# A change to a kernel

A Trainium2 kernel in Tile for eight cores. Each change is traced through the code before it is run; then its result is given, and at the end why.

## The reference

~~~python
import numpy as np
import jax
import jax.numpy as jnp
def _softmax(x, axis=-1):
    return jax.nn.softmax(x, axis=axis)
def _gelu(x):
    return jax.nn.gelu(x, approximate=True)
def _silu(x):
    return jax.nn.silu(x)
def _sigmoid(x):
    return jax.nn.sigmoid(x)
def _layernorm(x, axis=-1, eps=1e-05):
    m = jnp.mean(x, axis=axis, keepdims=True)
    v = jnp.var(x, axis=axis, keepdims=True)
    return (x - m) / jnp.sqrt(v + eps)
def _scatter_add(tgt, idx, src, axis=0):
    return tgt.at[idx].add(src)
def _segment_sum(src, seg, n):
    return jax.ops.segment_sum(src, seg, n)
kernel_name = 'mk_metaformer_d1_conv_nhwc256_r4_10b186'
def setup_float32(seed: int=0):
    np.random.seed(seed)
    _w = jnp.asarray
    def _rec_inputs():
        import jax
        import jax.numpy as jnp
        _gk = jax.random.key(0)
        x = -0.000125 + 0.9999 * jax.random.normal(jax.random.fold_in(_gk, 1), (32, 16, 16, 64), jnp.float32)
        return x
    x = _rec_inputs()
    def _L0_conv_setup():
        import jax, jax.numpy as jnp
        import numpy as np
        from jax import lax
        HEADS, DK, DV, WSZ = (8, 32, 32, 8)
        SCALE = DK ** (-0.5)
        def _conv(t, w):
            return lax.conv_general_dilated(t, w, (1, 1), 'SAME', dimension_numbers=('NHWC', 'HWIO', 'NHWC'))
        key = jax.random.key(0)
        ks = jax.random.split(key, 8)
        B, H, W, C = (32, 16, 16, 64)
        s1 = 1.0 / np.sqrt(C)
        s3 = 1.0 / np.sqrt(9 * C)
        return {'x': jax.random.normal(ks[0], (B, H, W, C), jnp.float32), 'w_q': jax.random.normal(ks[1], (1, 1, C, DK * HEADS), jnp.float32) * s1, 'w_k': jax.random.normal(ks[2], (1, 1, C, DK * HEADS), jnp.float32) * s1, 'w_v': jax.random.normal(ks[3], (1, 1, C, DV * HEADS), jnp.float32) * s1, 'w_local': jax.random.normal(ks[4], (3, 3, DV * HEADS, DV * HEADS), jnp.float32) * s3, 'b_local': jnp.zeros((DV * HEADS,), jnp.float32), 'w_out': jax.random.normal(ks[5], (1, 1, DV * HEADS, C), jnp.float32) * s1, 'b_out': jnp.zeros((C,), jnp.float32)}
    _L0_conv_all = _L0_conv_setup()
    _L0_conv_in = {k: v for k, v in _L0_conv_all.items() if k in ('w_q', 'w_k', 'w_v', 'w_local', 'b_local', 'w_out', 'b_out')}
    del _L0_conv_all
    def _L0_ffn_setup():
        import jax, jax.numpy as jnp
        import numpy as np
        TOP_K = 2
        key = jax.random.key(0)
        ks = jax.random.split(key, 4)
        B, L, D, H, E = (8, 1024, 64, 256, 8)
        s = 0.02
        return {'x': jax.random.normal(ks[0], (B, L, D), jnp.float32), 'Wg': jax.random.normal(ks[1], (D, E), jnp.float32) * s, 'bg': jnp.zeros((E,), jnp.float32), 'W1': jax.random.normal(ks[2], (E, D, H), jnp.float32) * s, 'b1': jnp.zeros((E, H), jnp.float32), 'W2': jax.random.normal(ks[3], (E, H, D), jnp.float32) * s, 'b2': jnp.zeros((E, D), jnp.float32)}
    _L0_ffn_all = _L0_ffn_setup()
    _L0_ffn_in = {k: v for k, v in _L0_ffn_all.items() if k in ('Wg', 'bg', 'W1', 'b1', 'W2', 'b2')}
    del _L0_ffn_all
    return {'x': x, 'L0_conv_w_q': _L0_conv_in['w_q'], 'L0_conv_w_k': _L0_conv_in['w_k'], 'L0_conv_w_v': _L0_conv_in['w_v'], 'L0_conv_w_local': _L0_conv_in['w_local'], 'L0_conv_b_local': _L0_conv_in['b_local'], 'L0_conv_w_out': _L0_conv_in['w_out'], 'L0_conv_b_out': _L0_conv_in['b_out'], 'L0_ffn_Wg': _L0_ffn_in['Wg'], 'L0_ffn_bg': _L0_ffn_in['bg'], 'L0_ffn_W1': _L0_ffn_in['W1'], 'L0_ffn_b1': _L0_ffn_in['b1'], 'L0_ffn_W2': _L0_ffn_in['W2'], 'L0_ffn_b2': _L0_ffn_in['b2']}
def reference_float32(x, L0_conv_w_q, L0_conv_w_k, L0_conv_w_v, L0_conv_w_local, L0_conv_b_local, L0_conv_w_out, L0_conv_b_out, L0_ffn_Wg, L0_ffn_bg, L0_ffn_W1, L0_ffn_b1, L0_ffn_W2, L0_ffn_b2):
    import jax
    import jax.numpy as jnp
    def _L0_conv_ref(x, w_q, w_k, w_v, w_local, b_local, w_out, b_out):
        import jax, jax.numpy as jnp
        import numpy as np
        from jax import lax
        HEADS, DK, DV, WSZ = (8, 32, 32, 8)
        SCALE = DK ** (-0.5)
        def _conv(t, w):
            return lax.conv_general_dilated(t, w, (1, 1), 'SAME', dimension_numbers=('NHWC', 'HWIO', 'NHWC'))
        B, H, W, C = x.shape
        nx, ny = (H // WSZ, W // WSZ)
        q = _conv(x, w_q)
        k = _conv(x, w_k)
        v = _conv(x, w_v)
        local_out = _conv(v, w_local) + b_local
        def to_windows(t, d):
            t = t.reshape(B, nx, WSZ, ny, WSZ, HEADS, d)
            return t.transpose(0, 1, 3, 5, 2, 4, 6).reshape(B * nx * ny, HEADS, WSZ * WSZ, d)
        qw, kw, vw = (to_windows(q, DK), to_windows(k, DK), to_windows(v, DV))
        dots = jnp.einsum('bhid,bhjd->bhij', qw, kw) * SCALE
        attn = jax.nn.softmax(dots, axis=-1)
        out = jnp.einsum('bhij,bhjd->bhid', attn, vw)
        out = out.reshape(B, nx, ny, HEADS, WSZ, WSZ, DV)
        out = out.transpose(0, 1, 4, 2, 5, 3, 6).reshape(B, H, W, HEADS * DV)
        out = out + local_out
        out = _conv(out, w_out) + b_out
        return out
    def _L0_ffn_ref(x, Wg, bg, W1, b1, W2, b2):
        import jax, jax.numpy as jnp
        import numpy as np
        TOP_K = 2
        B, L, D = x.shape
        E = W1.shape[0]
        xf = x.reshape(-1, D)
        gate_logits = xf @ Wg + bg
        top_w, top_i = jax.lax.top_k(gate_logits, TOP_K)
        top_w = jax.nn.softmax(top_w, axis=-1)
        w_dense = jnp.sum(jax.nn.one_hot(top_i, E, dtype=xf.dtype) * top_w[..., None], axis=1)
        out = jnp.zeros_like(xf)
        for e in range(E):
            h = jax.nn.gelu(xf @ W1[e] + b1[e], approximate=False)
            out = out + w_dense[:, e:e + 1] * (h @ W2[e] + b2[e])
        return out.reshape(B, L, D)
    def _gn(v, G=32, eps=1e-05):
        B_, H_, W_, C_ = v.shape
        g = v.reshape(B_, H_, W_, G, C_ // G)
        m = jnp.mean(g, axis=(1, 2, 4), keepdims=True)
        s = jnp.var(g, axis=(1, 2, 4), keepdims=True)
        return ((g - m) / jnp.sqrt(s + eps)).reshape(v.shape)
    def _ln_c(v, eps=1e-06):
        m = jnp.mean(v, axis=-1, keepdims=True)
        s = jnp.var(v, axis=-1, keepdims=True)
        return (v - m) / jnp.sqrt(s + eps)
    def _ln_t(v, eps=1e-05):
        m = jnp.mean(v, axis=-1, keepdims=True)
        s = jnp.var(v, axis=-1, keepdims=True)
        return (v - m) / jnp.sqrt(s + eps)
    def _to_tokens(v):
        B_, H_, W_, C_ = v.shape
        return v.reshape(B_, H_ * W_, C_)
    def _from_tokens(t, like):
        return t.reshape(like.shape)
    x = x + _L0_conv_ref(_ln_c(x), L0_conv_w_q, L0_conv_w_k, L0_conv_w_v, L0_conv_w_local, L0_conv_b_local, L0_conv_w_out, L0_conv_b_out)
    t = _to_tokens(x)
    t = t + _L0_ffn_ref(_ln_t(t), L0_ffn_Wg, L0_ffn_bg, L0_ffn_W1, L0_ffn_b1, L0_ffn_W2, L0_ffn_b2)
    x = _from_tokens(t, x)
    return x
_drawn_inputs = setup_float32
def setup_float32(seed=0):
    import zlib
    import numpy as np
    out = dict(_drawn_inputs(seed))
    spreads = {'L0_conv_b_local': (0.0, 0.1),
     'L0_conv_b_out': (0.0, 0.34),
     'L0_ffn_bg': (0.0, 0.654),
     'L0_ffn_b1': (0.0, 0.8),
     'L0_ffn_b2': (0.0, 0.492)}
    factors = {'L0_ffn_Wg': 3.725, 'L0_ffn_W1': 8.0, 'L0_ffn_W2': 8.0}
    for name, (base, spread) in spreads.items():
        noise = np.random.default_rng([zlib.crc32(name.encode()), seed]).standard_normal(out[name].shape)
        drawn = base * np.exp(spread * noise) if base else spread * noise
        out[name] = jnp.asarray(drawn.astype(out[name].dtype))
    for name, factor in factors.items():
        out[name] = (out[name] * factor).astype(out[name].dtype)
    return out
def setup_inputs():
    return {k: jnp.asarray(v).astype(jnp.bfloat16) for k, v in setup_float32(0).items()}
def reference(**inputs):
    out = reference_float32(**{k: v.astype(jnp.float32) for k, v in inputs.items()})
    return jax.tree.map(lambda v: v.astype(jnp.bfloat16), out)
~~~

## The kernel

This version passes the check below.

~~~python
from concourse import mybir
from concourse.libnrt import (
    PhysicalAddress,
    get_dma_mask_from_physical,
    logical_to_physical_core_id,
)
F32, BF, FH = mybir.dt.float32, mybir.dt.bfloat16, mybir.dt.float16
AF, ALU, AX = mybir.ActivationFunctionType, mybir.AluOpType, mybir.AxisListType
PHYS = lambda k, node=0: logical_to_physical_core_id(k, node, trn_type="TRN2")
def input_shard_spec():
    return {"x": (("core_a", "core_b", "hbm"), None, None, None)}
def send_to_root(tc, cc, sem, recv, slot_of, src, first):
    total = sum(
        bin(get_dma_mask_from_physical(PHYS(r), PHYS(0))).count("1") for r in range(1, 8)
    )
    for arm in tc.SwitchCoreId([mybir.EngineType.Pool], n=512):
        r = arm.logical % 8
        if r == 0:
            if first:
                cc.wait_entry_barrier(synchronizes=[recv])
            cc.wait_inc(sem, total, acquire=[recv])
            continue
        root = PHYS(arm.logical - r, arm.node_id_4)
        pa = PhysicalAddress.from_phys(root, node_id=arm.node_id_4)
        cc.remote_dma(
            slot_of(r), src, remote_sem=sem, pid=pa.pnc, routing_id=pa.rid,
            dma_engine_mask=get_dma_mask_from_physical(arm.pa.phys, root),
        )
def kernel(tc, ins, outs):
    from contextlib import ExitStack
    with ExitStack() as es:
        es.enter_context(tc.manual_schedule())
        build(tc, ins, outs, es)
def build(tc, ins, outs, es):
    nc = tc.nc
    V, S, G, T = nc.vector, nc.scalar, nc.gpsimd, nc.tensor
    flat = lambda a: a.rearrange("b h w c -> (b h w) c")
    xv = flat(ins["x"][:, :, :, :]).rearrange("(h p t) c -> h p t c", h=2, t=4)
    ov = flat(outs[0][:, :, :, :]).rearrange("(r h p t) c -> h p r (t c)", r=8, h=2, t=4)
    cp = es.enter_context(tc.tile_pool(name="const", bufs=1))
    wk = es.enter_context(tc.tile_pool(name="work", bufs=2))
    sm = es.enter_context(tc.tile_pool(name="small", bufs=4))
    pb = es.enter_context(tc.psum_pool(name="pbig", bufs=1))
    med = lambda i, shape, dt=F32: pb.tile(shape, dt, name=f"med{i}", tag=f"med{i}")
    big = lambda i: pb.tile([128, 2, 512], F32, name=f"big{i}", tag=f"big{i}")
    x = [cp.tile([128, 4, 64], BF, name=f"x{h}") for h in range(2)]
    nc.sync.dma_start(out=x[0][:], in_=xv[0])
    nc.scalar.dma_start(out=x[1][:], in_=xv[1])
    wq = cp.tile([64, 256], BF, name="wq")
    wk_ = cp.tile([128, 256], BF, name="wk_")
    wv = cp.tile([64, 256], BF, name="wv")
    sq = lambda k: ins[k][:, :, :, :].rearrange("a b i o -> (a b i) o")
    nc.sync.dma_start(out=wq[:], in_=sq("L0_conv_w_q"))
    nc.scalar.dma_start(out=wk_[64:128, :], in_=sq("L0_conv_w_k"))
    nc.sync.dma_start(out=wv[:], in_=sq("L0_conv_w_v"))
    wl = cp.tile([128, 2, 9, 256], BF, name="wl")
    wlv = ins["L0_conv_w_local"][:, :, :, :].rearrange("a b (k i) o -> k i (a b) o", k=2)
    for k in range(2):
        nc.sync.dma_start(out=wl[:, k], in_=wlv[k])
    wo = cp.tile([128, 2, 64], BF, name="wo")
    nc.sync.dma_start(out=wo[:], in_=sq("L0_conv_w_out").rearrange("(g p) o -> p g o", p=128))
    wop = cp.tile([128, 2, 64], BF, name="wop")
    wopv = sq("L0_conv_w_out").rearrange("(g s q) o -> g q s o", g=2, s=2)
    for g in range(2):
        nc.sync.dma_start(out=wop[64 * g:64 * g + 64], in_=wopv[g])
    w1 = cp.tile([128, 8, 256], BF, name="w1")
    nc.sync.dma_start(out=w1[0:64], in_=ins["L0_ffn_W1"][:, :, :].rearrange("e d h -> d e h"))
    wg = cp.tile([65, 8], BF, name="wg")
    nc.sync.dma_start(out=wg[0:64], in_=ins["L0_ffn_Wg"][:, :])
    w2 = cp.tile([128, 8, 2, 64], BF, name="w2")
    nc.sync.dma_start(out=w2[:], in_=ins["L0_ffn_W2"][:, :, :].rearrange("e (k p) d -> p (e k) d", p=128))
    bl = cp.tile([128, 2], BF, name="bl")
    bo = cp.tile([1, 64], BF, name="bo")
    b2r = cp.tile([32, 64], BF, name="b2r")
    idb = cp.tile([128, 128], BF, name="idb")
    G.memset(idb[:], 1.0)
    G.affine_select(out=idb[:], in_=idb[:], pattern=[[-1, 128]], compare_op=ALU.is_equal,
                    fill=0.0, base=0, channel_multiplier=1)
    mhalf = cp.tile([128, 4], F32, name="mhalf")
    G.memset(mhalf[:], -0.5)
    xpad = cp.tile([128, 4, 18, 18], FH, name="xpad")
    G.memset(xpad[:], 0.0)
    wrm = cp.tile([128, 512], BF, name="wrm")
    V.memset(wrm[:], 0.0)
    ones = cp.tile([128, 128], FH, name="ones")
    V.memset(ones[:], 1.0)
    vs = [cp.tile([128, 4, 8, 33], FH, name=f"vs{h}") for h in range(2)]
    for h in range(2):
        V.memset(vs[h][:, :, :, 32:33], 1.0)
    recv = [cp.tile([128, 7, 256], BF, name=f"recv{h}") for h in range(2)]
    V.memset(recv[0][:], 0.0)
    idh = cp.tile([128, 128], FH, name="idh")
    V.tensor_copy(idh[:], idb[:])
    S.copy(recv[1][:], wrm[:, 0:256].unsqueeze(1).broadcast_to([128, 7, 256]))
    selc = cp.tile([128, 2, 8], F32, name="selc")
    selk = cp.tile([128, 8, 64], BF, name="selk")
    wc = cp.tile([128, 2, 3, 64], FH, name="wc")
    xa = [cp.tile([128, 512], FH, name=f"xa{h}") for h in range(2)]
    def spin(ps, n, cols=512):
        for _ in range(n):
            T.matmul(out=ps, lhsT=wrm[:, 0:128], rhs=wrm[:, 0:cols], start=True, stop=True, skip_group_check=True)
    xc, xn = {}, {}
    def norm_stats(key, src, eps):
        st = sm.tile([128, 4, 6], F32, name="st")
        mv = sm.tile([128, 4, 2], F32, name="mv")
        rstd = sm.tile([128, 4], F32, name="rstd")
        for t in range(4):
            V.bn_stats(out=st[:, t], in_=src[:, t])
        for t in range(4):
            V.bn_aggr(out=mv[:, t], in_=st[:, t])
        V.tensor_scalar(out=rstd[:], in0=mv[:, :, 1], scalar1=eps, scalar2=None, op0=ALU.add)
        G.tensor_tensor(out=rstd[:], in0=rstd[:], in1=mhalf[:], op=ALU.pow)
        c = wk.tile([128, 4, 64], F32, name="xc")
        V.tensor_tensor(out=c[:], in0=src[:], in1=mv[:, :, 0:1].broadcast_to([128, 4, 64]), op=ALU.subtract)
        xc[key] = c, rstd
    def norm_apply(key):
        c, rstd = xc[key]
        n = wk.tile([128, 4, 64], FH, name="xn")
        V.tensor_tensor(out=n[:], in0=c[:], in1=rstd[:].unsqueeze(2).broadcast_to([128, 4, 64]), op=ALU.mult)
        xn[key] = n
    wvT = cp.tile([128, 2, 64], BF, name="wvT")
    aT = cp.tile([128, 2, 9, 64], FH, name="aT")
    def fold_wv(slot):
        pv = med(slot, [128, 2, 64], BF)
        for k in range(2):
            T.transpose(out=pv[:, k], in_=wv[:, 128 * k:128 * k + 128], identity=idb[0:64, 0:64])
        S.copy(wvT[:], pv[:])
    pas = {}
    def fold_a(slot, part, warm=0):
        pa = pas[part] = med(slot, [128, 8, 64])
        spin(pa[:].rearrange("p u c -> p (u c)"), warm)
        for u in range(8 * part, min(18, 8 * part + 8)):
            oh, tap = divmod(u, 9)
            for k in range(2):
                T.matmul(out=pa[:, u % 8], lhsT=wl[:, k, tap, 128 * oh:128 * oh + 128],
                         rhs=wvT[:, k], start=k == 0, stop=k == 1, skip_group_check=True)
    def fold_ae(part, copy):
        lo, hi = 8 * part, min(18, 8 * part + 8)
        copy(aT[:].rearrange("p o k c -> p (o k) c")[:, lo:hi], pas[part][:, 0:hi - lo])
    def fold_b(slot):
        pw = pas["b"] = med(slot, [128, 2, 3, 64])
        for tap in range(9):
            dr, dc = divmod(tap, 3)
            dst = pw[0:64, 0, dc] if dr == 0 else pw[64:128, dr - 1, dc]
            for oh in range(2):
                T.matmul(out=dst, lhsT=aT[:, oh, tap], rhs=wo[:, oh], start=oh == 0, stop=oh == 1)
    def fold_be(copy):
        copy(wc[64:128], pas["b"][64:128])
        copy(wc[0:64, 0], pas["b"][0:64, 0])
    blb = cp.tile([128, 2, 128], BF, name="blb")
    qs = [cp.tile([128, 2, 512], FH, name=f"qs{h}") for h in range(2)]
    ks = [cp.tile([128, 2, 512], FH, name=f"ks{h}") for h in range(2)]
    xw = [cp.tile([128, 512], FH, name=f"xw{h}") for h in range(2)]
    def transposes(slot, h, copy):
        px = med(slot, [128, 4, 128], FH)
        for t in range(4):
            T.transpose(out=px[0:64, t], in_=xn[h][:, t], identity=idh[:])
            T.transpose(out=px[64:128, t], in_=xn[h][:, t], identity=idh[:])
        copy(xw[h][:].rearrange("c (w n r g t) -> c w r n g t", w=4, n=2, r=8, g=2),
             px[:].rearrange("c t (w r n g) -> c w r n g t", w=4, r=8, n=2))
    def pad(h):
        for b in range(2):
            for lo, r in ((0, 1), (64, 0)):
                for n in range(2):
                    G.tensor_copy(
                        xpad[lo:lo + 64, 2 * h + b, r:r + 16, 1 + 8 * n:9 + 8 * n].rearrange("c (m r) w -> c m r w", m=2),
                        xw[h][lo:lo + 64].rearrange("c (b m n r w) -> c b n m r w", b=2, m=2, n=2, r=8)[:, b, n])
    pqk = {}
    def q_mm(h, banks):
        for g in range(2):
            T.matmul(out=banks[g], lhsT=wq[:, 128 * g:128 * g + 128], rhs=xw[h][0:64, :], start=True, stop=True)
        pqk[h, 0] = banks
    def k_mm(slot, h):
        pqk[h, 1] = pk = big(slot)
        for g in range(2):
            T.matmul(out=pk[:, g], lhsT=wk_[64:128, 128 * g:128 * g + 128], rhs=xw[h][64:128, :], start=True, stop=True)
    def q_out(h, g):
        S.mul(qs[h][:, g], pqk[h, 0][g], 32.0 ** -0.5)
    def k_out(h, copy, lo=0, hi=2):
        copy(ks[h][:, lo:hi], pqk[h, 1][:, lo:hi])
    pvs = {}
    def v_mm(slot, h):
        pvv = pvs[h] = big(slot)
        for wp in range(4):
            for ny in range(2):
                T.matmul(out=pvv[64 * ny:64 * ny + 64, wp // 2, 256 * (wp % 2):256 * (wp % 2) + 256],
                         lhsT=xw[h][0:64, 128 * wp + 64 * ny:128 * wp + 64 * ny + 64],
                         rhs=wv[:], start=True, stop=True)
    def v_out(h, copy, lo=0, hi=2):
        copy(vs[h][:, 2 * lo:2 * hi, :, 0:32], pvs[h][:, lo:hi].rearrange("p a (w h d) -> p (a w) h d", w=2, d=32))
    def win(a, r, g, wp, ny):
        return a[32 * r:32 * r + 32, g, 128 * wp + 64 * ny:128 * wp + 64 * ny + 64]
    def scores(ps, rr, lhs, rhs, mT=None):
        for g in range(2):
            for wp in range(4):
                c, k = 256 * g + 64 * wp, 4 * g + wp
                if mT is not None:
                    for r in (2 * rr, 2 * rr + 1):
                        for ny in range(2):
                            T.matmul(out=ps[64 * ny:64 * ny + 64, r % 2, c:c + 64],
                                     lhsT=selk[32 * r:32 * r + 32, k], rhs=mT[32 * r:32 * r + 32, 64 * ny:64 * ny + 64],
                                     start=True, stop=False, tile_position=(32 * r, 64 * ny), skip_group_check=True)
                for r in (2 * rr, 2 * rr + 1):
                    for ny in range(2):
                        T.matmul(out=ps[64 * ny:64 * ny + 64, r % 2, c:c + 64],
                                 lhsT=win(lhs, r, g, wp, ny), rhs=win(rhs, r, g, wp, ny),
                                 start=mT is None, stop=True, skip_group_check=mT is not None)
    sc, mxs, m4s, mTs, pr, ots = {}, {}, {}, {}, {}, {}
    def s_mm(slot, h, rr):
        sc[h, rr] = big(slot)
        scores(sc[h, rr], rr, qs[h], ks[h])
    def row_max(h, rr):
        mx = sm.tile([128, 2, 8], F32, name="mx")
        V.tensor_reduce(out=mx[:], in_=sc[h, rr][:].rearrange("p r (k j) -> p r k j", j=64), axis=AX.X, op=ALU.max)
        m4 = sm.tile([128, 4, 16], BF, name="m4")
        V.tensor_scalar(out=m4[:], in0=mx[:].rearrange("p r k -> p (r k)").unsqueeze(1).broadcast_to([128, 4, 16]),
                        scalar1=-1.0, scalar2=None, op0=ALU.mult)
        m4s[h, rr] = m4
    pmts = {}
    def max_T(slot, h, rr):
        if rr == 0:
            pmts[h] = med(slot, [128, 128], BF)
            mTs[h] = wk.tile([128, 128], BF, name="mT")
        lo = 64 * rr
        T.transpose(out=pmts[h][lo:lo + 64], in_=m4s[h, rr][:].rearrange("p c k -> p (c k)"), identity=idb[:])
    def max_out(h, rr, copy):
        lo = 64 * rr
        copy(mTs[h][lo:lo + 64], pmts[h][lo:lo + 64])
    def expo(h, rr):
        p = wk.tile([128, 2, 2, 4, 64], FH, name=f"p{rr}")
        S.activation(out=p[:].rearrange("p r g w i -> p r (g w i)"), in_=sc[h, rr][:], func=AF.Exp)
        pr[h, rr] = p
    def probs(slot, h, rr, warm=0):
        ps = big(slot)
        spin(ps[:, 0], warm)
        scores(ps, rr, ks[h], qs[h], mTs[h])
        sc[h, rr] = ps
    pos = {}
    def av_mm(slot, h, rr):
        po = big(slot)
        for off in range(2):
            for wl_ in range(2):
                for g in range(2):
                    for r in range(2):
                        for ny in range(2):
                            wh = ny ^ off
                            lo, c = 64 * ny, 33 * (4 * wl_ + 2 * g + r)
                            T.matmul(out=po[lo:lo + 64, wh, c:c + 33],
                                     lhsT=pr[h, rr][lo:lo + 64, r, g, 2 * wh + wl_],
                                     rhs=vs[h][lo:lo + 64, 2 * wh + wl_, 4 * g + 2 * rr + r], start=True, stop=True,
                                     tile_position=(lo, lo))
        pos[h, rr] = po
    def av_out(h, rr):
        pv = pos[h, rr][:, :, 0:264].rearrange("p w (k d) -> p w k d", d=33)
        rc = sm.tile([128, 2, 8], F32, name="rc")
        V.reciprocal(rc[:], pv[:, :, :, 32])
        ot = wk.tile([128, 4, 128], FH, name=f"ot{rr}")
        V.tensor_tensor(out=ot[:].rearrange("p (a b) (k d) -> p a (b k) d", a=2, d=32), in0=pv[:, :, :, 0:32],
                        in1=rc[:].unsqueeze(3).broadcast_to([128, 2, 8, 32]), op=ALU.mult)
        ots[h, rr] = ot
    pts, os_ = {}, {}
    def untoken(slot, h, rr):
        if rr == 0:
            os_[h] = wk.tile([128, 2, 512], FH, name="o")
        if slot == 2:
            if rr == 0:
                pts[h] = pb.tile([128, 2, 8, 128], FH, name="big2", tag="big2")
            pt = pts[h, rr] = pts[h][:, rr, 0:4]
        else:
            pt = pts[h, rr] = med(slot, [128, 4, 128], FH)[:]
        for wp in range(4):
            T.transpose(out=pt[:, wp].rearrange("p (r n c) -> p n r c", r=8, n=2),
                        in_=ots[h, rr][:, wp], identity=idh[:])
    def untoken_out(h, rr, copy):
        copy(os_[h][:, rr], pts[h, rr].rearrange("p w i -> p (w i)"))
    cT = [cp.tile([128, 256], FH, name=f"cT{h}") for h in range(2)]
    pcs = {}
    def conv(slot, h, warm=0):
        pc = pcs[h] = med(slot, [128, 256])
        spin(pc[:], warm, 256)
        for grp in range(2):
            for dc in range(3):
                for b in range(2):
                    T.matmul(out=pc[64 * b:64 * b + 64].rearrange("c (r w) -> c r w", r=16), lhsT=wc[:, grp, dc],
                             rhs=xpad[:, 2 * h + b, grp:grp + 16, dc:dc + 16],
                             start=grp == 0 and dc == 0, stop=grp == 1 and dc == 2, skip_group_check=True)
    def conv_out(h, copy):
        copy(cT[h][:], pcs[h][:])
    x2s, accp = {}, {}
    def project_a(slot, h):
        acc = accp[h] = med(slot, [128, 4, 64])
        for g in range(2):
            T.matmul(out=acc[:], lhsT=blb[:, g], rhs=wo[:, g].unsqueeze(1).broadcast_to([128, 4, 64]),
                     start=g == 0, stop=False, skip_group_check=True)
        T.matmul(out=acc[:], lhsT=ones[0:1, :], rhs=bo[:].unsqueeze(1).broadcast_to([1, 4, 64]),
                 start=False, stop=False, skip_group_check=True)
        for t in range(4):
            for b in range(2):
                lo = 64 * b
                T.matmul(out=acc[lo:lo + 64, t], lhsT=cT[h][lo:lo + 64, t::4], rhs=idh[lo:lo + 64, lo:lo + 64],
                         start=False, stop=False, skip_group_check=True)
    def project_b(h):
        acc = accp[h]
        for rr in range(2):
            for t in range(4):
                T.matmul(out=acc[:, t], lhsT=os_[h][:, rr, t::4], rhs=wop[:, rr], start=False, stop=rr == 1, skip_group_check=True)
        x2 = x2s[h] = cp.tile([128, 4, 64], F32, name=f"x2{h}")
        V.tensor_tensor(out=x2[:], in0=acc[:], in1=x[h][:], op=ALU.add)
    b2b = cp.tile([32, 4, 64], FH, name="b2b")
    def build_b2():
        G.tensor_copy(b2b[:], b2r[:].unsqueeze(1).broadcast_to([32, 4, 64]))
        G.affine_select(out=b2b[:], in_=b2b[:], pattern=[[-8, 4], [0, 64]], compare_op=ALU.is_ge,
                        fill=0.0, base=0, channel_multiplier=1)
        G.affine_select(out=b2b[:], in_=b2b[:], pattern=[[8, 4], [0, 64]], compare_op=ALU.is_ge,
                        fill=0.0, base=7, channel_multiplier=-1)
    def ffn_in(slot, h):
        px = med(slot, [64, 4, 128], FH)
        for t in range(4):
            T.transpose(out=px[:, t], in_=xn[2 + h][:, t], identity=idh[:])
        V.tensor_copy(xa[h][0:64, :], px[:].rearrange("c t p -> c (t p)"))
    gt = {}
    bc8 = lambda a: a.unsqueeze(2).broadcast_to([128, 4, 8])
    def gates_a(slot, h):
        pg = med(slot, [128, 4, 8])
        for t in range(4):
            T.matmul(out=pg[:, t], lhsT=xa[h][0:65, 128 * t:128 * t + 128], rhs=wg[:], start=True, stop=True)
        lg = sm.tile([128, 4, 8], F32, name="lg")
        V.tensor_copy(lg[:], pg[:])
        top = sm.tile([128, 4, 8], F32, name="top")
        for t in range(4):
            V.max(out=top[:, t], in_=lg[:, t])
        d = sm.tile([128, 4], F32, name="d")
        V.tensor_tensor(out=d[:], in0=top[:, :, 0], in1=top[:, :, 1], op=ALU.subtract)
        m1 = sm.tile([128, 4, 8], F32, name="m1")
        m2 = sm.tile([128, 4, 8], F32, name="m2")
        V.tensor_tensor(out=m1[:], in0=lg[:], in1=bc8(top[:, :, 0]), op=ALU.is_ge)
        V.tensor_tensor(out=m2[:], in0=lg[:], in1=bc8(top[:, :, 1]), op=ALU.is_ge)
        gt[h] = d, m1, m2
    def gates_b(h):
        d, m1, m2 = gt[h]
        th = sm.tile([128, 4], F32, name="th")
        S.activation(out=th[:], in_=d[:], func=AF.Tanh, scale=0.5)
        w2nd = sm.tile([128, 4], F32, name="w2nd")
        V.tensor_scalar(out=w2nd[:], in0=th[:], scalar1=-0.5, scalar2=0.5, op0=ALU.mult, op1=ALU.add)
        V.tensor_tensor(out=m1[:], in0=m1[:], in1=bc8(th[:]), op=ALU.mult)
        V.tensor_tensor(out=m2[:], in0=m2[:], in1=bc8(w2nd[:]), op=ALU.mult)
        w = sm.tile([128, 4, 8], F32, name="w")
        V.tensor_tensor(out=w[:], in0=m1[:], in1=m2[:], op=ALU.add)
        wh = sm.tile([128, 4, 8], FH, name="wh")
        V.tensor_copy(wh[:], w[:])
        gt[h] = w, wh
    acc = {}
    def gates_c(slot, h):
        pt = med(slot, [32, 128], FH)
        T.transpose(out=pt[:], in_=gt[h][1][:].rearrange("p t e -> p (t e)"), identity=idh[:])
        wT = sm.tile([32, 128], FH, name="wT")
        V.tensor_copy(wT[:], pt[:])
        gt[h] = gt[h][0], wT
    def gates_d(slot, h):
        pb2 = med(slot, [128, 4, 64])
        T.matmul(out=pb2[:].rearrange("p t c -> p (t c)"), lhsT=gt[h][1][:], rhs=b2b[:].rearrange("p t c -> p (t c)"),
                 start=True, stop=True)
        acc[h] = cp.tile([128, 4, 64], F32, name=f"acc{h}")
        V.tensor_tensor(out=acc[h][:], in0=pb2[:], in1=x2s[h][:], op=ALU.add)
    Sc, Vc = S.copy, V.tensor_copy
    pq0 = big(0)
    spin(pq0[:, 0], 9)
    G.memset(w1[64:128].rearrange("p e h -> p (e h)").bitcast(mybir.dt.uint32), 0)
    norm_stats(0, x[0], 1e-6)
    norm_stats(1, x[1], 1e-6)
    norm_apply(0)
    fold_wv(0)
    transposes(1, 0, Sc)
    norm_apply(1)
    for b in range(2):
        V.tensor_tensor(out=selc[:, b], in0=idb[:, 40 * b:40 * b + 8], in1=idb[:, 64 + 40 * b:72 + 40 * b], op=ALU.add)
    V.tensor_tensor(out=selc[:, 0], in0=selc[:, 0], in1=selc[:, 1], op=ALU.add)
    V.tensor_copy(selk[:], selc[:, 0].unsqueeze(2).broadcast_to([128, 8, 64]))
    G.dma_start(out=bl[:], in_=ins["L0_conv_b_local"][:].rearrange("(g p) -> p g", p=128), allow_slow_non_contiguous=True)
    G.dma_start(out=bo[:], in_=ins["L0_conv_b_out"][:].rearrange("(o c) -> o c", o=1))
    G.memset(wc[0:64, 1], 0.0)
    spin(pq0[:, 0], 2)
    q_mm(0, [pq0[:, 0], pq0[:, 1]])
    k_mm(1, 0)
    q_out(0, 0)
    q_out(0, 1)
    k_out(0, Vc)
    transposes(0, 1, Sc)
    pad(0)
    v_mm(2, 0)
    fold_a(1, 0, 1)
    fold_ae(0, Sc)
    s_mm(0, 0, 0)
    row_max(0, 0)
    s_mm(1, 0, 1)
    q_mm(1, [med(0, [128, 512])[:], med(1, [128, 512])[:]])
    q_out(1, 0)
    q_out(1, 1)
    v_out(0, Sc, 0, 1)
    k_mm(0, 1)
    max_T(0, 0, 0)
    max_out(0, 0, Sc)
    v_out(0, Sc, 1, 2)
    k_out(1, Sc)
    row_max(0, 1)
    fold_a(1, 1, 1)
    fold_ae(1, Vc)
    probs(2, 0, 0)
    max_T(0, 0, 1)
    max_out(0, 1, Sc)
    expo(0, 0)
    s_mm(0, 1, 0)
    probs(1, 0, 1)
    expo(0, 1)
    row_max(1, 0)
    fold_a(1, 2)
    fold_ae(2, Vc)
    pad(1)
    av_mm(2, 0, 0)
    max_T(0, 1, 0)
    max_out(1, 0, Sc)
    s_mm(0, 1, 1)
    fold_b(1)
    fold_be(Sc)
    av_out(0, 0)
    av_mm(1, 0, 1)
    conv(1, 0, 1)
    conv_out(0, Sc)
    untoken(2, 0, 0)
    untoken_out(0, 0, Sc)
    av_out(0, 1)
    row_max(1, 1)
    V.tensor_copy(blb[:], bl[:].unsqueeze(2).broadcast_to([128, 2, 128]))
    for h in range(2):
        G.memset(xa[h][64:128, :], 0.0)
        G.memset(xa[h][64:65, :], 1.0)
    G.dma_start(out=w1[64:65], in_=ins["L0_ffn_b1"][:, :].rearrange("(o e) h -> o e h", o=1))
    G.dma_start(out=wg[64:65], in_=ins["L0_ffn_bg"][:].rearrange("(o e) -> o e", o=1))
    for t in range(4):
        G.dma_start(out=b2r[8 * t:8 * t + 8], in_=ins["L0_ffn_b2"][:, :])
    build_b2()
    untoken(2, 0, 1)
    untoken_out(0, 1, Sc)
    probs(1, 1, 0)
    expo(1, 0)
    project_a(1, 0)
    project_b(0)
    max_T(0, 1, 1)
    max_out(1, 1, Sc)
    v_mm(2, 1)
    v_out(1, Sc)
    norm_stats(2, x2s[0], 1e-5)
    probs(0, 1, 1, 1)
    expo(1, 1)
    av_mm(1, 1, 0)
    norm_apply(2)
    av_out(1, 0)
    conv(0, 1)
    conv_out(1, Vc)
    units = [(h, e) for h in range(2) for e in range(8)]
    ph, ht, obs = {}, {}, {}
    def hidden(u, first=True):
        h, e = units[u]
        if first:
            ph[u] = big((2, 1, 0)[u % 3])
        for k in range(2):
            T.matmul(out=ph[u][:, k], lhsT=w1[:, e, 128 * k:128 * k + 128], rhs=xa[h][:], start=True, stop=True)
    def send(h):
        obf = obs[h][:].rearrange("p t c -> p (t c)")
        send_to_root(tc, cc, cc.sems[h], recv[h][:], lambda r: recv[h][:, r - 1], obf, h == 0)
        nc.sync.dma_start(out=ov[h][:, 0], in_=obf)
        nc.sync.dma_start(out=ov[h][:, 1:8], in_=recv[h][:])
    pys, side = {}, {}
    def out_mm(u):
        h, e = units[u]
        py = pys[u] = med(0, [128, 4, 64])
        for t in range(4):
            for k in range(2):
                T.matmul(out=py[:, t], lhsT=ht[u][:, k, 128 * t:128 * t + 128], rhs=w2[:, e, k],
                         start=k == 0, stop=k == 1)
    def combine(u):
        h, e = units[u]
        py = pys.pop(u)
        yw = wk.tile([128, 4, 64], F32, name=f"yw{e % 2}")
        V.tensor_tensor(out=yw[:], in0=py[:], in1=gt[h][0][:, :, e:e + 1].broadcast_to([128, 4, 64]), op=ALU.mult)
        if e < 5:
            G.tensor_tensor(out=acc[h][:], in0=acc[h][:], in1=yw[:], op=ALU.add)
        elif e == 5:
            side[h] = yw
        elif e == 6:
            V.tensor_tensor(out=yw[:], in0=yw[:], in1=side[h][:], op=ALU.add)
            V.tensor_tensor(out=yw[:], in0=yw[:], in1=acc[h][:], op=ALU.add)
            side[h] = yw
        else:
            obs[h] = cp.tile([128, 4, 64], BF, name=f"ob{h}")
            V.tensor_tensor(out=obs[h][:], in0=yw[:], in1=side[h][:], op=ALU.add)
    def gelu(u):
        ht[u] = wk.tile([128, 2, 512], FH, name="ht")
        S.activation(out=ht[u][:], in_=ph[u][:], func=AF.Gelu)
    ph[0] = big(2)
    spin(ph[0][:, 0], 3)
    ffn_in(1, 0)
    spin(ph[0][:, 0], 1)
    hidden(0, False)
    gates_a(1, 0)
    av_mm(0, 1, 1)
    av_out(1, 1)
    hidden(1)
    gelu(0)
    gates_b(0)
    untoken(1, 1, 0)
    untoken_out(1, 0, Vc)
    hidden(2)
    gelu(1)
    out_mm(0)
    hidden(3)
    untoken(1, 1, 1)
    untoken_out(1, 1, Vc)
    gates_c(1, 0)
    gates_d(1, 0)
    combine(0)
    gelu(2)
    out_mm(1)
    hidden(4)
    project_a(1, 1)
    project_b(1)
    combine(1)
    norm_stats(3, x2s[1], 1e-5)
    cc = es.enter_context(tc.collective(
        replica_groups=[list(range(8))], shared_outs=[r[:] for r in recv], sems=2))
    gelu(3)
    out_mm(2)
    hidden(5)
    combine(2)
    norm_apply(3)
    gelu(4)
    out_mm(3)
    hidden(6)
    ffn_in(1, 1)
    combine(3)
    gelu(5)
    out_mm(4)
    hidden(7)
    gates_a(1, 1)
    combine(4)
    gelu(6)
    gates_b(1)
    out_mm(5)
    hidden(8)
    combine(5)
    gelu(7)
    gates_c(1, 1)
    out_mm(6)
    hidden(9)
    gates_d(1, 1)
    combine(6)
    for u in range(8, 16):
        gelu(u)
        out_mm(u - 1)
        if u + 2 < 16:
            hidden(u + 2)
        combine(u - 1)
        if u == 11:
            send(0)
    out_mm(15)
    combine(15)
    send(1)
~~~

## The check

Each version is built for the chip and then run in the instruction-level simulator with its race detector on. The run must end, and the outputs must be finite and agree with the reference within bounds. A version can fail by a data race, a semaphore race, a deadlock, NaN or inf, wrong values, a read of memory that it has not written, or a refusal by the build. The simulator fills memory that was never written with NaN and refuses most reads of bytes that still belong to an earlier tile. Tile gives a tile its slot at its first write; tiles of one tag take their slots in the order in which the code first writes them, while other ready work may be reordered; a deadlock over slots is found when the kernel is built.

## Change 1, to the kernel above

~~~diff
--- before.py
+++ after.py
@@ -137,8 +137,9 @@
     def fold_ae(part, copy):
         lo, hi = 8 * part, min(18, 8 * part + 8)
         copy(aT[:].rearrange("p o k c -> p (o k) c")[:, lo:hi], pas[part][:, 0:hi - lo])
-    def fold_b(slot):
+    def fold_b(slot, warm=0):
         pw = pas["b"] = med(slot, [128, 2, 3, 64])
+        spin(pw[:].rearrange("p a b c -> p (a b c)"), warm, 384)
         for tap in range(9):
             dr, dc = divmod(tap, 3)
             dst = pw[0:64, 0, dc] if dr == 0 else pw[64:128, dr - 1, dc]
@@ -170,8 +171,9 @@
         for g in range(2):
             T.matmul(out=banks[g], lhsT=wq[:, 128 * g:128 * g + 128], rhs=xw[h][0:64, :], start=True, stop=True)
         pqk[h, 0] = banks
-    def k_mm(slot, h):
+    def k_mm(slot, h, warm=0):
         pqk[h, 1] = pk = big(slot)
+        spin(pk[:, 0], warm)
         for g in range(2):
             T.matmul(out=pk[:, g], lhsT=wk_[64:128, 128 * g:128 * g + 128], rhs=xw[h][64:128, :], start=True, stop=True)
     def q_out(h, g):
@@ -179,8 +181,9 @@
     def k_out(h, copy, lo=0, hi=2):
         copy(ks[h][:, lo:hi], pqk[h, 1][:, lo:hi])
     pvs = {}
-    def v_mm(slot, h):
+    def v_mm(slot, h, warm=0):
         pvv = pvs[h] = big(slot)
+        spin(pvv[:, 0], warm)
         for wp in range(4):
             for ny in range(2):
                 T.matmul(out=pvv[64 * ny:64 * ny + 64, wp // 2, 256 * (wp % 2):256 * (wp % 2) + 256],
@@ -206,8 +209,9 @@
                                  lhsT=win(lhs, r, g, wp, ny), rhs=win(rhs, r, g, wp, ny),
                                  start=mT is None, stop=True, skip_group_check=mT is not None)
     sc, mxs, m4s, mTs, pr, ots = {}, {}, {}, {}, {}, {}
-    def s_mm(slot, h, rr):
+    def s_mm(slot, h, rr, warm=0):
         sc[h, rr] = big(slot)
+        spin(sc[h, rr][:, 0], warm)
         scores(sc[h, rr], rr, qs[h], ks[h])
     def row_max(h, rr):
         mx = sm.tile([128, 2, 8], F32, name="mx")
@@ -236,8 +240,9 @@
         scores(ps, rr, ks[h], qs[h], mTs[h])
         sc[h, rr] = ps
     pos = {}
-    def av_mm(slot, h, rr):
+    def av_mm(slot, h, rr, warm=0):
         po = big(slot)
+        spin(po[:, 0], warm)
         for off in range(2):
             for wl_ in range(2):
                 for g in range(2):
@@ -287,25 +292,29 @@
     def conv_out(h, copy):
         copy(cT[h][:], pcs[h][:])
     x2s, accp = {}, {}
-    def project_a(slot, h):
+    xb = [cp.tile([128, 4, 64], F32, name=f"xb{h}") for h in range(2)]
+    def fold_bias(slot, copy):
+        pbias = med(slot, [128, 64])
+        for g in range(2):
+            T.matmul(out=pbias[:], lhsT=blb[:, g], rhs=wo[:, g], start=g == 0, stop=False)
+        T.matmul(out=pbias[:], lhsT=ones[0:1, :], rhs=bo[:], start=False, stop=True)
+        bias = cp.tile([128, 64], F32, name="bias")
+        copy(bias[:], pbias[:])
+        for h in range(2):
+            G.tensor_tensor(out=xb[h][:], in0=x[h][:], in1=bias[:].unsqueeze(1).broadcast_to([128, 4, 64]), op=ALU.add)
+    def project(slot, h):
         acc = accp[h] = med(slot, [128, 4, 64])
-        for g in range(2):
-            T.matmul(out=acc[:], lhsT=blb[:, g], rhs=wo[:, g].unsqueeze(1).broadcast_to([128, 4, 64]),
-                     start=g == 0, stop=False, skip_group_check=True)
-        T.matmul(out=acc[:], lhsT=ones[0:1, :], rhs=bo[:].unsqueeze(1).broadcast_to([1, 4, 64]),
-                 start=False, stop=False, skip_group_check=True)
         for t in range(4):
             for b in range(2):
                 lo = 64 * b
                 T.matmul(out=acc[lo:lo + 64, t], lhsT=cT[h][lo:lo + 64, t::4], rhs=idh[lo:lo + 64, lo:lo + 64],
-                         start=False, stop=False, skip_group_check=True)
-    def project_b(h):
-        acc = accp[h]
+                         start=True, stop=False, skip_group_check=True)
         for rr in range(2):
             for t in range(4):
                 T.matmul(out=acc[:, t], lhsT=os_[h][:, rr, t::4], rhs=wop[:, rr], start=False, stop=rr == 1, skip_group_check=True)
+    def project_out(h):
         x2 = x2s[h] = cp.tile([128, 4, 64], F32, name=f"x2{h}")
-        V.tensor_tensor(out=x2[:], in0=acc[:], in1=x[h][:], op=ALU.add)
+        V.tensor_tensor(out=x2[:], in0=accp[h][:], in1=xb[h][:], op=ALU.add)
     b2b = cp.tile([32, 4, 64], FH, name="b2b")
     def build_b2():
         G.tensor_copy(b2b[:], b2r[:].unsqueeze(1).broadcast_to([32, 4, 64]))
@@ -349,7 +358,7 @@
         wh = sm.tile([128, 4, 8], FH, name="wh")
         V.tensor_copy(wh[:], w[:])
         gt[h] = w, wh
-    acc = {}
+    acc, zs = {}, {}
     def gates_c(slot, h):
         pt = med(slot, [32, 128], FH)
         T.transpose(out=pt[:], in_=gt[h][1][:].rearrange("p t e -> p (t e)"), identity=idh[:])
@@ -360,8 +369,8 @@
         pb2 = med(slot, [128, 4, 64])
         T.matmul(out=pb2[:].rearrange("p t c -> p (t c)"), lhsT=gt[h][1][:], rhs=b2b[:].rearrange("p t c -> p (t c)"),
                  start=True, stop=True)
-        acc[h] = cp.tile([128, 4, 64], F32, name=f"acc{h}")
-        V.tensor_tensor(out=acc[h][:], in0=pb2[:], in1=x2s[h][:], op=ALU.add)
+        z = zs[h] = cp.tile([128, 4, 64], F32, name=f"z{h}")
+        V.tensor_tensor(out=z[:], in0=pb2[:], in1=x2s[h][:], op=ALU.add)
     Sc, Vc = S.copy, V.tensor_copy
     pq0 = big(0)
     spin(pq0[:, 0], 9)
@@ -422,6 +431,7 @@
     s_mm(0, 1, 1)
     fold_b(1)
     fold_be(Sc)
+    V.tensor_copy(blb[:], bl[:].unsqueeze(2).broadcast_to([128, 2, 128]))
     av_out(0, 0)
     av_mm(1, 0, 1)
     conv(1, 0, 1)
@@ -429,8 +439,8 @@
     untoken(2, 0, 0)
     untoken_out(0, 0, Sc)
     av_out(0, 1)
+    fold_bias(1, Sc)
     row_max(1, 1)
-    V.tensor_copy(blb[:], bl[:].unsqueeze(2).broadcast_to([128, 2, 128]))
     for h in range(2):
         G.memset(xa[h][64:128, :], 0.0)
         G.memset(xa[h][64:65, :], 1.0)
@@ -443,8 +453,8 @@
     untoken_out(0, 1, Sc)
     probs(1, 1, 0)
     expo(1, 0)
-    project_a(1, 0)
-    project_b(0)
+    project(1, 0)
+    project_out(0)
     max_T(0, 1, 1)
     max_out(1, 1, Sc)
     v_mm(2, 1)
@@ -481,87 +491,94 @@
     def combine(u):
         h, e = units[u]
         py = pys.pop(u)
-        yw = wk.tile([128, 4, 64], F32, name=f"yw{e % 2}")
+        if e == 0:
+            yw = acc[h] = cp.tile([128, 4, 64], F32, name=f"acc{h}")
+        else:
+            yw = wk.tile([128, 4, 64], F32, name=f"yw{e % 2}")
         V.tensor_tensor(out=yw[:], in0=py[:], in1=gt[h][0][:, :, e:e + 1].broadcast_to([128, 4, 64]), op=ALU.mult)
-        if e < 5:
+        if 0 < e < 5:
             G.tensor_tensor(out=acc[h][:], in0=acc[h][:], in1=yw[:], op=ALU.add)
         elif e == 5:
+            V.tensor_tensor(out=yw[:], in0=yw[:], in1=zs[h][:], op=ALU.add)
             side[h] = yw
         elif e == 6:
-            V.tensor_tensor(out=yw[:], in0=yw[:], in1=side[h][:], op=ALU.add)
-            V.tensor_tensor(out=yw[:], in0=yw[:], in1=acc[h][:], op=ALU.add)
-            side[h] = yw
-        else:
+            V.tensor_tensor(out=side[h][:], in0=side[h][:], in1=yw[:], op=ALU.add)
+            V.tensor_tensor(out=side[h][:], in0=side[h][:], in1=acc[h][:], op=ALU.add)
+        elif e == 7:
             obs[h] = cp.tile([128, 4, 64], BF, name=f"ob{h}")
             V.tensor_tensor(out=obs[h][:], in0=yw[:], in1=side[h][:], op=ALU.add)
     def gelu(u):
         ht[u] = wk.tile([128, 2, 512], FH, name="ht")
         S.activation(out=ht[u][:], in_=ph[u][:], func=AF.Gelu)
     ph[0] = big(2)
-    spin(ph[0][:, 0], 3)
+    spin(ph[0][:, 0], 6)
     ffn_in(1, 0)
-    spin(ph[0][:, 0], 1)
     hidden(0, False)
-    gates_a(1, 0)
     av_mm(0, 1, 1)
     av_out(1, 1)
+    gates_a(1, 0)
     hidden(1)
-    gelu(0)
-    gates_b(0)
     untoken(1, 1, 0)
     untoken_out(1, 0, Vc)
     hidden(2)
-    gelu(1)
+    gelu(0)
+    gates_b(0)
+    hidden(3)
     out_mm(0)
-    hidden(3)
+    combine(0)
     untoken(1, 1, 1)
     untoken_out(1, 1, Vc)
+    gelu(1)
+    hidden(4)
+    out_mm(1)
+    combine(1)
+    project(1, 1)
+    project_out(1)
+    norm_stats(3, x2s[1], 1e-5)
+    gelu(2)
+    hidden(5)
+    out_mm(2)
+    combine(2)
     gates_c(1, 0)
-    gates_d(1, 0)
-    combine(0)
-    gelu(2)
-    out_mm(1)
-    hidden(4)
-    project_a(1, 1)
-    project_b(1)
-    combine(1)
-    norm_stats(3, x2s[1], 1e-5)
     cc = es.enter_context(tc.collective(
         replica_groups=[list(range(8))], shared_outs=[r[:] for r in recv], sems=2))
     gelu(3)
-    out_mm(2)
-    hidden(5)
-    combine(2)
+    hidden(6)
+    out_mm(3)
+    combine(3)
+    gates_d(1, 0)
     norm_apply(3)
     gelu(4)
-    out_mm(3)
-    hidden(6)
+    hidden(7)
     ffn_in(1, 1)
-    combine(3)
+    out_mm(4)
+    combine(4)
     gelu(5)
-    out_mm(4)
-    hidden(7)
+    hidden(8)
+    out_mm(5)
+    combine(5)
     gates_a(1, 1)
-    combine(4)
     gelu(6)
     gates_b(1)
-    out_mm(5)
-    hidden(8)
-    combine(5)
+    hidden(9)
+    out_mm(6)
+    combine(6)
     gelu(7)
+    hidden(10)
+    out_mm(7)
+    combine(7)
     gates_c(1, 1)
-    out_mm(6)
-    hidden(9)
+    gelu(8)
+    hidden(11)
+    out_mm(8)
+    combine(8)
     gates_d(1, 1)
-    combine(6)
-    for u in range(8, 16):
+    for u in range(9, 16):
         gelu(u)
-        out_mm(u - 1)
-        if u + 2 < 16:
-            hidden(u + 2)
-        combine(u - 1)
+        if u + 3 < 16:
+            hidden(u + 3)
+        out_mm(u)
+        combine(u)
         if u == 11:
             send(0)
-    out_mm(15)
-    combine(15)
     send(1)
~~~

### Trace

1. The hunks, in order.
 - `fold_b`, `k_mm`, `v_mm`, `s_mm`, `av_mm` gain `warm=0` and a `spin` into their own PSUM tile (med or big tags).
 - `project_a` and `project_b` go. `fold_bias` (med tag, `bias`, `xb[h]`), `project` (med tag, `cT`, `os_`) and `project_out` (`x2`) come in. The conv matmuls change from `start=False` to `start=True`.
 - `gates_d` writes `zs[h]` instead of `acc[h]`.
 - The `blb` copy moves ahead of `av_out(0, 0)`, and `fold_bias(1, Sc)` sits before `row_max(1, 1)`.
 - `combine` makes `acc[h]` at e == 0, adds `zs` at e == 5, and accumulates into `side[h]` at e == 6.
 - The tail is reordered: `hidden` runs three units ahead and `out_mm(u)` follows `gelu(u)`.

2. The `warm` arguments. Every printed caller of the five functions leaves `warm` at 0, so `range(0)` issues nothing. In `fold_b` the view is 2·3·64 = 384 columns, 1536 bytes, within a bank. These hunks add no instruction.

3. `fold_bias`: who writes its operands? `bl` and `bo` are loaded by `G.dma_start` early. `V.tensor_copy(blb[:], ...)` now precedes the matmuls in the code. The three matmuls cover one [128, 64] region: the first has `start=True`, two have `start=False`, and no other group opens in between. `med(1)` was last held by `conv(1, 0, 1)`, read by `conv_out(0, Sc)` beforehand. `copy(bias[:], pbias[:])` moves PSUM to SBUF on ScalarE, and the GpSimd add reads only SBUF (`x[h]`, `bias`). The PSUM rule against GpSimd is not touched. `xb[h]` is whole before `project_out` reads it.

4. The new tail: can a big slot be waited on for ever? `hidden(u)` takes big (2, 1, 0)[u % 3]. `hidden(1)` takes big1 after `av_out(1, 0)`; `hidden(2)` takes big0 after `av_out(1, 1)`. `hidden(3)` takes big2, whose holder `ph[0]` is read by `gelu(0)`, printed before it. A middle trip: at u = 9, `gelu(9)` precedes `hidden(12)`, both on big2. The last is u = 12, with `hidden(15)` on big2 after `gelu(12)`. Each release stands before the reuse in program order, so no cycle forms.

5. `ht` has two slots. `gelu(2)` needs the slot of `gelu(0)`, whose reader `out_mm(0)` stands earlier; `gelu(15)` needs `out_mm(13)`, also earlier. med0 alternates `out_mm(u)` and `combine(u)`. On med1, `gates_a(1, 0)`, the two `untoken` calls, `project(1, 1)`, `gates_c`, `gates_d` and `ffn_in` each have their evacuation printed before the next allocation. Slots close.

6. `combine`: are its names bound in time? `combine(0)` reads `gt[0][0]`, set to `w` by `gates_b(0)`; `gates_c` keeps element 0. `zs[0]` is set by `gates_d(1, 0)` before `combine(5)`; `zs[1]` by `gates_d(1, 1)` after `combine(8)`, before `combine(13)`. At e == 0 `yw` is `acc[h]` itself and no branch follows. The side tile is the e = 5 `yw1`; e = 7 takes the other `yw1` slot, so it is not overwritten. The sum is acc(e0..e4) + e5 + z + e6 + e7: complete. `send(0)` at u = 11 follows `combine(7)`.

7. `project`: does the accumulation survive? `acc` is [128, 4, 64] F32: 1024 bytes per partition, one 2 KiB bank. The lines are:
 `T.matmul(out=acc[lo:lo + 64, t], lhsT=cT[h]..., rhs=idh..., start=True, stop=False, skip_group_check=True)`
 and later
 `T.matmul(out=acc[:, t], lhsT=os_[h][:, rr, t::4], rhs=wop[:, rr], start=False, ...)`.
 The Trainium skill's PSUM page states that a first-in-group matmul clears the written bits over the whole bank for the quadrants it writes, then sets them for its own columns; data stay.
 - t = 0, b = 0: partitions 0–63, columns 0–63. Bits for the bank in quadrants 0 and 1 clear, then columns 0–63 set. b = 1 does the same in quadrants 2 and 3.
 - t = 1: the bank's bits clear again, those of columns 0–63 included; only 64–127 are set.
 - t = 2: only 128–191 are set.
 - t = 3: only 192–255 are set.
 At the end columns 0–191 hold conv data with clear bits.

8. The second loop, with `start=False`. rr = 0, t = 0: bits clear in columns 0–63, so the product of `os_[h][:, 0, 0::4]` overwrites the conv value and sets the bits. t = 1 and t = 2 do the same. t = 3: bits set, so it adds. rr = 1 adds everywhere. Does any line restore the conv part? `project_out` adds only `xb[h]`, which is x plus bias. The conv contribution for t = 0, 1, 2 is gone, three quarters of the tokens, in both h.

9. Did the old code suffer the same? It opened with one bias matmul over all of `acc[:]` with `start=True`, setting every bit of the 256 columns, and every later matmul had `start=False`. The removed bias matmul was thus the opener that the conv matmuls leaned on. Other loops with several starts per bank, such as `fold_a` and `fold_b`, finish each group before the next one starts in the same quadrants, so lost bits do not matter there.

10. What would be seen? `skip_group_check=True` is on these matmuls, so the group check does not speak. The skill states that such a mistake raises no error and shows only as wrong numbers. The overwritten values are finite. The lost term is the 3×3 local convolution through `w_out`, built from unit-variance normalised input; it is no rounding residue. It enters x2, the gate's top-2 choice and the output.

11. Weighing: slots, names and operands of the tail close in steps 3 to 6. The bank-wide clear by repeated `start=True` in `project` is certain on every schedule, since TensorE matmuls complete in program order. The forecast is a run that ends with finite outputs that disagree with the reference.

Verdict before the run: it gives wrong values (chance of passing: 4 in 100).

### Result

The version gave wrong values.

~~~text
AssertionError: relative error 8.709964e-01 > 2e-2
assert 0.870996446152447 < 0.02
~~~

## Trying a fix

Steps 7 to 9 found this fault: in `project`, four bank-clearing starts per quadrant precede the `os_` matmuls, so the conv term is lost for t = 0 to 2. That explains the relative error 0.871 against 2e-2. Each t group must finish before the next opens.

~~~diff
--- before.py
+++ after.py
@@ -310,6 +310,5 @@
                 T.matmul(out=acc[lo:lo + 64, t], lhsT=cT[h][lo:lo + 64, t::4], rhs=idh[lo:lo + 64, lo:lo + 64],
                          start=True, stop=False, skip_group_check=True)
-        for rr in range(2):
-            for t in range(4):
+            for rr in range(2):
                 T.matmul(out=acc[:, t], lhsT=os_[h][:, rr, t::4], rhs=wop[:, rr], start=False, stop=rr == 1, skip_group_check=True)
     def project_out(h):
~~~

For each t, the two conv matmuls cover all 128 partitions and set the bits of 64 columns, and both `os_` matmuls add before t + 1 clears the bank. Later clears leave finished data alone. The patch adds no matmul, tile or byte, and both `os_` halves are evacuated before either call of `project`. A second fault behind the wrong values, in the new `combine` or bias path, remains possible but recounts clean. Chance of passing: 93 in 100.

The patched version passed the check.

The run confirms that nesting `rr` inside the t loop cures the fault and that the new tail meets the bounds in the simulator; the patched version was not run on a chip. It gives up nothing of the change and adds no order across engines. "Each t group must finish before the next opens" is too strong: `start=True` only at t = 0 would also serve, because later columns would find clear bits.

## Why change 1 failed

By the Trainium skill's PSUM page, an opening matmul clears the written bits of the whole bank in its quadrants, and a later `start=False` matmul overwrites where the bit is clear. Before the change one opener over all of `acc[:]` stood ahead of every accumulation. A chip would be harmed too: the page measures this rule on trn2 and says that no error is raised.

The trace in hindsight. The forecast was right. Step 7 decided it, counting the clears t by t, and step 8 carried them into the overwriting `start=False` matmuls. Step 9 rightly names what protected the old code.

The slots of step 4 recount correctly. Step 5 holds for the users of med1: each is evacuated before the next allocation, and `ffn_in(1, 0)`, which stands before `gates_a(1, 0)`, is evacuated by its own `V.tensor_copy`.

The patched version leaves the tail untouched and passed, which agrees with steps 4 to 6.

To carry over. Where several `start=True` matmuls open column ranges of one PSUM bank in the same quadrants, check that each range receives its last accumulating matmul before the next opener there. An alternative is one opener, issued first, whose clear covers all those quadrants, with `start=False` on every later matmul.
